# A change to a kernel

A Trainium2 kernel in raw Bass. Each change is traced through the code before it is run; then its result is given, and at the end why.

## The inputs

From the reference program:

~~~python
kernel_name = 'mk_adaln_ffn_d1_seqx_r8_0ed05b'
~~~

The reference program's inputs, by name, type and shape:

~~~text
x: float32 [2, 512, 128]
cond_512: float32 [2, 64]
L0_cond_down_project: float32 [128, 32]
L0_cond_down_gamma: float32 [64, 32]
L0_cond_down_beta: float32 [64, 32]
L0_cond_up_project: float32 [32, 128]
L0_cond_up_gamma: float32 [64, 128]
L0_cond_up_beta: float32 [64, 128]
L0_ffn_gate_W: float32 [8, 128]
L0_ffn_w1_e: float32 [8, 128, 512]
L0_ffn_w3_e: float32 [8, 128, 512]
L0_ffn_w2_e: float32 [8, 512, 128]
L0_ffn_w1_s: float32 [8, 128, 64]
L0_ffn_w3_s: float32 [8, 128, 64]
L0_ffn_w2_s: float32 [8, 64, 128]
~~~

## The kernel

This version passes the check below.

~~~python
from contextlib import ExitStack
import concourse.bass as bass
from concourse import mybir
F32 = mybir.dt.float32
F32R = mybir.dt.float32r
BF16 = mybir.dt.bfloat16
I32 = mybir.dt.int32
U32 = mybir.dt.uint32
ALU = mybir.AluOpType
ACT = mybir.ActivationFunctionType
AX = mybir.AxisListType.X
P = 128
TOPK = 2
RING = 4
AHEAD = 3
RAW = 4
def build(nc, x_cols, params, w13, w2, out, B):
    D, T = x_cols.shape
    S = T // B
    TT = T // P
    TB = S // P
    E = w13.shape[1] - 1
    F = w13.shape[2] // 2
    FC = F // P
    H = 32
    C = 64
    SHARED = E
    UNITS = B * FC
    NT = TOPK * TT + E - 1
    NTP = NT + NT % 2
    PAIRS = TOPK * TT
    ALPHA = 0.5
    GATE_SHARED = ALPHA / E
    MODS = 2 * H + 2 * D
    AT_MODS, AT_COND, AT_DOWN, AT_UP = 0, MODS, MODS + B, MODS + B + H
    AT_GATE = AT_UP + D
    assert D == P and S == F == 512 and UNITS == 8 and NT == 23 and AT_GATE + E == params.shape[1]
    with ExitStack() as ctx:
        def sb(name, shape, dt=F32):
            return ctx.enter_context(nc.sbuf_tensor(name, shape, dt))
        def psum(name, shape, dt=F32):
            return ctx.enter_context(nc.psum_tensor(name, shape, dt))
        def sem(name):
            return ctx.enter_context(nc.semaphore(name))
        x2_rows = nc.dram_tensor("x2_rows", [T, 2 * D], F32R, kind="Internal").ap()
        sum_b = nc.dram_tensor("sum_b", [T + P, D], F32, kind="Internal").ap()
        sums = [out, sum_b]
        raw = sb("raw", [P, RAW, 3 * F])
        w13_hi = sb("w13_hi", [P, E + 1, 2 * F], F32R)
        w13_lo = sb("w13_lo", [P, E + 1, 2 * F], F32R)
        w2_parts = sb("w2_parts", [P, E + 1, FC, 2, D], F32R)
        pr = sb("pr", [P, params.shape[1]])
        xT = sb("xT", [P, T])
        cond_wide = sb("cond_wide", [C, B, P])
        w_down = sb("w_down", [P, B, H])
        w_up = sb("w_up", [H, B, D])
        small = sb("small", [P, T])
        inner = small[0:H]
        yT = small[:, 0:S]
        x2T = sb("x2T", [P, T])
        x2h = sb("x2h", [P, T], F32R)
        x2l = sb("x2l", [P, T], F32R)
        x2_parts = sb("x2_parts", [P, TT, 2, D], F32R)
        ident = sb("ident", [P, P])
        ident_r = sb("ident_r", [P, P], F32R)
        zeros = sb("zeros", [P, D])
        warm = sb("warm", [P, 512], BF16)
        desc = sb("desc", [P, E])
        thresholds = sb("thresholds", [P, TT])
        tile_iota = sb("tile_iota", [P, NTP])
        slot_iota = sb("slot_iota", [P, P])
        token_iota = sb("token_iota", [P, TT])
        dump_row = sb("dump_row", [P, 1])
        before = sb("before", [P, P], BF16)
        ones = sb("ones", [P, P], BF16)
        top = sb("top", [P, TOPK, TT])
        below = sb("below", [P, TOPK, TT, E])
        left = sb("left", [P, TT, E])
        cand = sb("cand", [P, TT, E])
        best = sb("best", [P, TT])
        chosen = sb("chosen", [P, TOPK, TT, E])
        sel = sb("sel", [P, TT, E], BF16)
        exps = sb("exps", [P, TT, E])
        exp_second = sb("exp_second", [P, TT])
        total = sb("total", [P, TT])
        gates = sb("gates", [P, TOPK, TT])
        filled = sb("filled", [P, E, TT])
        base = sb("base", [P, 4, 4 + E])
        place = sb("place", [P, TT, E])
        place_of = sb("place_of", [P, TOPK, TT, E])
        pos_f = sb("pos_f", [P, PAIRS])
        pos = sb("pos", [P, PAIRS], I32)
        in_tile = sb("in_tile", [P, PAIRS], I32)
        tile_at = sb("tile_at", [P, PAIRS], I32)
        hot_slot = x2_parts[:].rearrange("p j k d -> p (j k) d")
        hot_tile = sb("hot_tile", [P, PAIRS, NTP])
        payload = sb("payload", [P, PAIRS, 3], F32R)
        spread = sb("spread", [P, PAIRS, 3, NTP], F32R)
        slot_info = sb("slot_info", [P, 3, NTP])
        passed = sb("passed", [P, NTP, E])
        expert_of = sb("expert_of", [P, NTP])
        empty = sb("empty", [P, NTP])
        src_idx = sb("src_idx", [P, NTP], U32)
        dst_idx = sb("dst_idx", [P, NTP], U32)
        slot_gate = sb("slot_gate", [P, NTP])
        tile_expert = sb("tile_expert", [P, NTP], I32)
        xg = sb("xg", [P, RING, 2 * D], F32R)
        xs = sb("xs", [P, 2, 2, P], F32R)
        silu = sb("silu", [P, 2, F])
        h = sb("h", [P, 2, F])
        hh = sb("hh", [P, 2, F], F32R)
        hl = sb("hl", [P, 2, F], F32R)
        y_main = small[:, S:S + 2 * D].rearrange("p (s d) -> p s d", s=2)
        y = small[:, S + 2 * D:S + 4 * D].rearrange("p (s d) -> p s d", s=2)
        shared_rows = x2T[:].rearrange("p (j d) -> p j d", d=D)
        gu = psum("gu", [P, 4, 512])
        hT = psum("hT", [P, 2, 512])
        y_end = {NT - 2: gu[:, 2 + NT % 2], NT - 1: gu[:, NT % 2]}
        px = psum("px", [P, 512])
        py = psum("py", [P, 512])
        params_in, x_in = sem("params_in"), sem("x_in")
        w13_in = [sem(f"w13_in{r}") for r in range(RAW)]
        w2_in = [sem(f"w2_in{r}") for r in range(RAW)]
        consts, consts_step, warm_ready = sem("consts"), sem("consts_step"), sem("warm_ready")
        hi_done = sem("hi_done")
        lo_vector, lo_pool = sem("lo_vector"), sem("lo_pool")
        cond_ready, mods_done, scaled = sem("cond_ready"), sem("mods_done"), sem("scaled")
        down_ready, up_ready = sem("down_ready"), sem("up_ready")
        inner_done, relu_done, adapted = sem("inner_done"), sem("relu_done"), sem("adapted")
        x2_done, x2h_done, x2l_done = sem("x2_done"), sem("x2h_done"), sem("x2l_done")
        rows_turned, rows_done, x2_stored = sem("rows_turned"), sem("rows_done"), sem("x2_stored")
        step_done, gate_done, slot_done = sem("step_done"), sem("gate_done"), sem("slot_done")
        logits_done, below_done, second_done, exps_done = (
            sem("logits_done"), sem("below_done"), sem("second_done"), sem("exps_done"))
        sel_done, places_done, hot_done, dispatched = (
            sem("sel_done"), sem("places_done"), sem("hot_done"), sem("dispatched"))
        src_ready, dst_ready, experts_ready = sem("src_ready"), sem("dst_ready"), sem("experts_ready")
        g_done, u_done, silu_done, h_done = sem("g_done"), sem("u_done"), sem("silu_done"), sem("h_done")
        hh_done, hl_done = sem("hh_done"), sem("hl_done")
        unit_added = sem("unit_added")
        yT_copied, y_turned, shared_done = sem("yT_copied"), sem("y_turned"), sem("shared_done")
        gathered = [sem(f"gathered{r}") for r in range(RING)]
        scattered = [sem(f"scattered{s}") for s in range(2)]
        xT_done, xs_done, hT_done, y_done, y_main_done, y_out = (
            sem("xT_done"), sem("xs_done"), sem("hT_done"), sem("y_done"), sem("y_main_done"), sem("y_out"))
        sums_set, zeros_set, merged = sem("sums_set"), sem("zeros_set"), sem("merged")
        block = ctx.enter_context(nc.Block())
        def expert_at(n):
            return SHARED if n == 0 else n - 1
        def lo_count(n):
            if n in LO_ON_POOL:
                return lo_pool, 2 * (LO_ON_POOL.index(n) + 1)
            return lo_vector, 2 * sum(m not in LO_ON_POOL for m in range(n + 1))
        def w2_raw(r):
            return raw[:, r, 2 * F:3 * F].rearrange("p (c d) -> p c d", c=FC)
        def tile_loop(eng, first, last, step):
            rounds = (last - first + 1) // RING
            with eng.Fori(0, rounds) as i:
                for k in range(RING):
                    step(RING * i + (first + k), i + (first + k) // RING, (first + k) % RING)
            for t in range(first + RING * rounds, last + 1):
                step(t, t // RING, t % RING)
        @block.sync
        def _(sp):
            sp.dma_start(pr[:], params).then_inc(params_in, 16)
            sp.dma_start(xT[:], x_cols).then_inc(x_in, 16)
            for n in range(E + 1):
                e, r = expert_at(n), n % RAW
                if n >= RAW:
                    split_by, count = lo_count(n - RAW)
                    sp.wait_ge(split_by, count)
                sp.dma_start(raw[:, r, 0:2 * F], w13[:, e]).then_inc(w13_in[r], 16)
                sp.dma_start(raw[:, r, 2 * F:3 * F], w2[:, e]).then_inc(w2_in[r], 16)
                if n == 2:
                    sp.wait_ge(consts, 1)
                    sp.dma_start(out[T:T + P], zeros[:]).then_inc(zeros_set, 16)
                    sp.dma_start(sum_b.rearrange("(a p) d -> p a d", p=P),
                                 zeros[:].unsqueeze(1).to_broadcast([P, TT + 1, D])).then_inc(zeros_set, 16)
                for b in range(B if n == SUMS_AFTER else 0):
                    sp.wait_ge(shared_done, b + 1)
                    sp.dma_start(out[S * b:S * b + S].rearrange("(j p) d -> p j d", p=P),
                                 shared_rows[:, TB * b:TB * b + TB]).then_inc(sums_set, 16)
                for b in range(B if n == STORE_AFTER else 0):
                    sp.wait_ge(rows_done, b + 1)
                    sp.dma_start(x2_rows.rearrange("(j p) d -> p j d", p=P)[:, TB * b:TB * b + TB].bitcast(F32),
                                 x2_parts[:, TB * b:TB * b + TB].rearrange("p j k d -> p j (k d)").bitcast(F32)
                                 ).then_inc(x2_stored, 16)
            sp.wait_ge(sums_set, 16 * B)
            sp.wait_ge(zeros_set, 16 * 2)
            sp.wait_ge(x2_stored, 16 * B)
        @block.gpsimd
        def _(pool):
            nc.gpsimd.memset(warm[:], 0.0).then_inc(warm_ready, 1)
            nc.gpsimd.memset(ident[:], 0.0).then_inc(consts_step, 1)
            nc.gpsimd.memset(before[:], 0.0).then_inc(consts_step, 1)
            nc.gpsimd.memset(ones[:], 1.0).then_inc(consts_step, 1)
            pool.wait_ge(consts_step, 3)
            nc.gpsimd.affine_select(out=ident[:], in_=ident[:], compare_op=ALU.not_equal, fill=1.0,
                                    base=0, pattern=[[-1, P]], channel_multiplier=1).then_inc(consts_step, 1)
            nc.gpsimd.affine_select(out=before[:], in_=before[:], compare_op=ALU.is_ge, fill=1.0,
                                    base=0, pattern=[[-1, P]], channel_multiplier=1).then_inc(consts_step, 1)
            pool.wait_ge(consts_step, 5)
            nc.gpsimd.tensor_copy(ident_r[:], ident[:]).then_inc(consts_step, 1)
            for ap, pattern, start, per_partition in (
                (desc[:], [[-1, E]], E, 0),
                (thresholds[:], [[P, TT]], 0, 0),
                (tile_iota[:], [[1, NTP]], 0, 0),
                (slot_iota[:], [[1, P]], 0, 0),
                (token_iota[:], [[P, TT]], 1, 1),
                (dump_row[:], [[0, 1]], T + 1, 1),
            ):
                nc.gpsimd.iota(ap, pattern=pattern, base=start, channel_multiplier=per_partition,
                               allow_small_or_imprecise_dtypes=True).then_inc(consts_step, 1)
            nc.gpsimd.memset(zeros[:], 0.0).then_inc(consts_step, 1)
            pool.wait_ge(consts_step, 13)
            for k in range(TOPK):
                nc.gpsimd.tensor_copy(payload[:, TT * k:TT * k + TT, 0], token_iota[:]).then_inc(consts_step, 1)
            pool.wait_ge(consts_step, 15)
            nc.gpsimd.memset(thresholds[:, 0:1], -1.0).then_inc(consts, 1)
            def weights_lo(n, part):
                e, r = expert_at(n), n % RAW
                pool.wait_ge(hi_done, 2 * n + part + 1)
                if part == 0:
                    nc.gpsimd.tensor_tensor(w13_lo[:, e], raw[:, r, 0:2 * F], w13_hi[:, e].bitcast(F32),
                                            ALU.subtract).then_inc(lo_pool, 1)
                else:
                    nc.gpsimd.tensor_tensor(w2_parts[:, e, :, 1], w2_raw(r), w2_parts[:, e, :, 0].bitcast(F32),
                                            ALU.subtract).then_inc(lo_pool, 1)
            def unit_lo(u):
                pool.wait_ge(hh_done, u + 1)
                nc.gpsimd.tensor_tensor(hl[:, u % 2], h[:, u % 2], hh[:, u % 2].bitcast(F32),
                                        ALU.subtract).then_inc(hl_done, 1)
            for n in (0, 1):
                weights_lo(n, 0)
                weights_lo(n, 1)
            unit_lo(0)
            unit_lo(1)
            unit_lo(2)
            weights_lo(2, 0)
            unit_lo(3)
            def gather(t):
                if t >= RING:
                    pool.wait_ge(xT_done, t - RING + 1)
                nc.gpsimd.indirect_dma_start(
                    out=xg[:, t % RING], out_offset=None, in_=x2_rows,
                    in_offset=bass.IndirectOffsetOnAxis(ap=src_idx[:, t:t + 1], axis=0),
                ).then_inc(gathered[t % RING], 16)
            def scatter_add(t):
                pool.wait_ge(y_out, t + 1)
                if t >= 2:
                    pool.wait_ge(scattered[t % 2], 16 * (t // 2))
                nc.gpsimd.indirect_dma_start(
                    out=sums[t % 2], out_offset=bass.IndirectOffsetOnAxis(ap=dst_idx[:, t:t + 1], axis=0),
                    in_=y[:, t % 2], in_offset=None, compute_op=ALU.add,
                ).then_inc(scattered[t % 2], 16)
            pool.wait_ge(x2_stored, 16 * B)
            pool.wait_ge(src_ready, 1)
            gather(0)
            gather(1)
            weights_lo(2, 1)
            weights_lo(4, 0)
            gather(2)
            gather(3)
            weights_lo(4, 1)
            for t in range(4, RING + AHEAD - 1):
                gather(t)
            weights_lo(6, 0)
            gather(RING + AHEAD - 1)
            weights_lo(6, 1)
            pool.wait_ge(dst_ready, 1)
            pool.wait_ge(zeros_set, 16 * 2)
            pool.wait_ge(sums_set, 16 * B)
            for t in range(NT):
                if t + RING + AHEAD < NT:
                    gather(t + RING + AHEAD)
                scatter_add(t)
            pool.wait_ge(scattered[0], 16 * ((NT + 1) // 2))
            pool.wait_ge(scattered[1], 16 * (NT // 2))
            pool.dma_start(out[0:T], sum_b[0:T], accum_op=ALU.add,
                           max_dma_last_dim=8192).then_inc(merged, 16)
            pool.wait_ge(merged, 16)
        @block.scalar
        def _(act):
            def weights_hi(n, part):
                e, r = expert_at(n), n % RAW
                if part == 0:
                    act.wait_ge(w13_in[r], 16 * (n // RAW + 1))
                    nc.scalar.activation(w13_hi[:, e], raw[:, r, 0:2 * F], ACT.Copy).then_inc(hi_done, 1)
                else:
                    act.wait_ge(w2_in[r], 16 * (n // RAW + 1))
                    nc.scalar.activation(w2_parts[:, e, :, 0], w2_raw(r), ACT.Copy).then_inc(hi_done, 1)
            def silu_g(n, s):
                act.wait_ge(g_done, n + 1)
                nc.scalar.activation(silu[:, s], gu[:, s], ACT.Silu).then_inc(silu_done, 1)
            def rows_out(b):
                act.wait_ge(rows_turned, b + 1)
                nc.scalar.activation(x2_parts[:, TB * b:TB * b + TB].rearrange("p j k d -> p (j k d)"),
                                     hT[:].rearrange("p k c -> p (k c)"), ACT.Copy).then_inc(rows_done, 1)
            def unit_hi(u):
                act.wait_ge(h_done, u + 1)
                if u >= 2:
                    act.wait_ge(unit_added, u - 1)
                nc.scalar.activation(hh[:, u % 2], h[:, u % 2], ACT.Copy).then_inc(hh_done, 1)
            def shared_out(b):
                act.wait_ge(y_turned, b + 1)
                nc.scalar.activation(shared_rows[:, TB * b:TB * b + TB].rearrange("p j d -> p (j d)"), py[:],
                                     ACT.Copy).then_inc(shared_done, 1)
            weights_hi(0, 0)
            weights_hi(0, 1)
            for b in range(B):
                act.wait_ge(x2_done, b + 1)
                nc.scalar.activation(x2h[:, S * b:S * b + S], x2T[:, S * b:S * b + S], ACT.Copy).then_inc(x2h_done, 1)
            weights_hi(1, 0)
            weights_hi(1, 1)
            act.wait_ge(below_done, 1)
            nc.scalar.activation(exps[:], below[:, 0], ACT.Exp).then_inc(exps_done, 1)
            silu_g(0, 0)
            rows_out(0)
            unit_hi(0)
            silu_g(1, 1)
            rows_out(1)
            for u in range(2, UNITS):
                if u < SILU_FIRST_FROM:
                    unit_hi(u - 1)
                    silu_g(u, u % 2)
                else:
                    silu_g(u, u % 2)
                    if u == UNITS - 1:
                        weights_hi(5, 0)
                    unit_hi(u - 1)
                if u in (2, 3, 4):
                    weights_hi(u, 0)
                    weights_hi(u, 1)
            def split_x(t, s):
                act.wait_ge(xT_done, t + 1)
                nc.scalar.activation(xs[:, s].rearrange("p k q -> p (k q)"), px[:, 0:2 * P],
                                     ACT.Copy).then_inc(xs_done, 1)
            def split_h(t, s):
                act.wait_ge(hT_done, t + 1)
                nc.scalar.activation(hh[:, s], hT[:, s], ACT.Copy).then_inc(hh_done, 1)
            def y_first(t, s, acc=py):
                act.wait_ge(y_done, t + 1)
                nc.scalar.activation(y_main[:, s], acc[:, 0:D], ACT.Copy).then_inc(y_main_done, 1)
            split_x(0, 0)
            unit_hi(UNITS - 1)
            shared_out(0)
            def step(t, turn, r):
                s = r % 2
                silu_g(UNITS + t, s)
                split_x(t + 1, 1 - s)
                if not isinstance(t, int) or t >= 1:
                    split_h(t - 1, 1 - s)
                if not isinstance(t, int) or t >= 2:
                    y_first(t - 2, s)
            for t in range(LOOP_FROM):
                step(t, t // RING, t % RING)
                if t == 1:
                    shared_out(1)
                for n, part in HI_AFTER_TILE.get(t, ()):
                    weights_hi(n, part)
            tile_loop(act, LOOP_FROM, NT - 2, step)
            silu_g(UNITS + NT - 1, (NT - 1) % 2)
            split_h(NT - 2, (NT - 2) % 2)
            y_first(NT - 3, (NT - 3) % 2)
            split_h(NT - 1, (NT - 1) % 2)
            y_first(NT - 2, (NT - 2) % 2, y_end[NT - 2])
            y_first(NT - 1, (NT - 1) % 2, y_end[NT - 1])
        @block.vector
        def _(dve):
            tt, ts, stt = nc.vector.tensor_tensor, nc.vector.tensor_scalar, nc.vector.scalar_tensor_tensor
            reduce = nc.vector.tensor_reduce
            steps, gate_steps, slot_steps = [0], [0], [0]
            def gate_step(ins):
                gate_steps[0] += 1
                ins.then_inc(gate_done, 1)
            def slot_step(ins):
                slot_steps[0] += 1
                ins.then_inc(slot_done, 1)
            def step_on(ins, wait=True):
                steps[0] += 1
                ins.then_inc(step_done, 1)
                if wait:
                    dve.wait_ge(step_done, steps[0])
            def wide(a):
                return a.unsqueeze(2).to_broadcast([P, TT, E])
            def weights_lo(n, part):
                e, r = expert_at(n), n % RAW
                dve.wait_ge(hi_done, 2 * n + part + 1)
                if part == 0:
                    tt(w13_lo[:, e], raw[:, r, 0:2 * F], w13_hi[:, e].bitcast(F32), ALU.subtract).then_inc(lo_vector, 1)
                else:
                    tt(w2_parts[:, e, :, 1], w2_raw(r), w2_parts[:, e, :, 0].bitcast(F32),
                       ALU.subtract).then_inc(lo_vector, 1)
            def unit_mix(u):
                dve.wait_ge(u_done, u + 1)
                dve.wait_ge(silu_done, u + 1)
                if u >= 2:
                    dve.wait_ge(hl_done, u - 1)
                stt(h[:, u % 2], silu[:, u % 2], GATE_SHARED, gu[:, 2 + u % 2], ALU.mult, ALU.mult).then_inc(h_done, 1)
            def unit_lo(u):
                dve.wait_ge(hh_done, u + 1)
                dve.wait_ge(hl_done, u)
                tt(hl[:, u % 2], h[:, u % 2], hh[:, u % 2].bitcast(F32), ALU.subtract).then_inc(hl_done, 1)
            def yT_out(b):
                dve.wait_ge(unit_added, FC * (b + 1))
                if b:
                    dve.wait_ge(y_turned, b)
                tt(yT, hT[:, b], xT[:, S * b:S * b + S], ALU.add).then_inc(yT_copied, 1)
            dve.wait_ge(params_in, 16)
            nc.vector.tensor_copy(cond_wide[:], pr[0:C, AT_COND:AT_COND + B].unsqueeze(2).to_broadcast([C, B, P])
                                  ).then_inc(cond_ready, 1)
            dve.wait_ge(mods_done, 1)
            tt(w_down[:], gu[:, 2:4, 0:H], pr[:, AT_DOWN:AT_DOWN + H].unsqueeze(1).to_broadcast([P, B, H]),
               ALU.mult).then_inc(scaled, 1)
            step_on(nc.vector.memset(base[:], 0.0), wait=False)
            dve.wait_ge(scaled, 1)
            tt(w_down[:], w_down[:], gu[:, 2:4, H:2 * H], ALU.add).then_inc(down_ready, 1)
            dve.wait_ge(mods_done, 2)
            tt(w_up[:], gu[0:H, 0:2, 2 * H:2 * H + D], pr[0:H, AT_UP:AT_UP + D].unsqueeze(1).to_broadcast([H, B, D]),
               ALU.mult).then_inc(scaled, 1)
            dve.wait_ge(scaled, 2)
            tt(w_up[:], w_up[:], gu[0:H, 0:2, 2 * H + D:2 * H + 2 * D], ALU.add).then_inc(up_ready, 1)
            for b in range(B):
                dve.wait_ge(inner_done, b + 1)
                ts(inner[:, S * b:S * b + S], gu[0:H, 2 + b], 0.0, None, ALU.max).then_inc(relu_done, 1)
            dve.wait_ge(x_in, 16)
            for b in range(B):
                dve.wait_ge(adapted, b + 1)
                tt(x2T[:, S * b:S * b + S], hT[:, b], xT[:, S * b:S * b + S], ALU.add).then_inc(x2_done, 1)
            for b in range(B):
                dve.wait_ge(x2h_done, b + 1)
                tt(x2l[:, S * b:S * b + S], x2T[:, S * b:S * b + S], x2h[:, S * b:S * b + S].bitcast(F32),
                   ALU.subtract).then_inc(x2l_done, 1)
            dve.wait_ge(consts, 1)
            desc_w = desc[:].unsqueeze(1).to_broadcast([P, TT, E])
            def pick(k, logits, signal):
                step_on(reduce(top[:, k], logits, AX, ALU.max))
                tt(below[:, k], logits, wide(top[:, k]), ALU.subtract).then_inc(signal, 1)
                dve.wait_ge(signal, 1)
                step_on(stt(cand[:], below[:, k], 0.0, desc_w, ALU.is_equal, ALU.mult))
                step_on(reduce(best[:], cand[:], AX, ALU.max))
                step_on(tt(chosen[:, k], cand[:], wide(best[:]), ALU.is_equal))
            dve.wait_ge(logits_done, 1)
            pick(0, px[:, 0:TT * E].rearrange("p (j e) -> p j e", e=E), below_done)
            step_on(stt(left[:], chosen[:, 0], -1e30, below[:, 0], ALU.mult, ALU.add))
            pick(1, left[:], second_done)
            tt(sel[:], chosen[:, 0], chosen[:, 1], ALU.add).then_inc(sel_done, 1)
            unit_mix(0)
            dve.wait_ge(exps_done, 1)
            gate_step(reduce(total[:], exps[:], AX, ALU.add))
            gate_step(tt(left[:], exps[:], chosen[:, 1], ALU.mult))
            dve.wait_ge(places_done, 1)
            slot_step(tt(filled[:], px[:, TT * E:TT * E + E].unsqueeze(2).to_broadcast([P, E, TT]),
                         thresholds[:].unsqueeze(1).to_broadcast([P, E, TT]), ALU.is_gt))
            dve.wait_ge(gate_done, gate_steps[0])
            gate_step(nc.vector.reciprocal(total[:], total[:]))
            gate_step(reduce(exp_second[:], left[:], AX, ALU.add))
            dve.wait_ge(slot_done, slot_steps[0])
            slot_step(reduce(base[:, 0, 4:], filled[:], AX, ALU.add))
            dve.wait_ge(gate_done, gate_steps[0])
            gate_step(ts(gates[:, 0], total[:], 1.0 - ALPHA, None, ALU.mult))
            dve.wait_ge(slot_done, slot_steps[0])
            slot_step(tt(base[:, 1, 4:], base[:, 0, 4:], base[:, 0, 3:3 + E], ALU.add))
            gate_step(stt(gates[:, 1], total[:], 1.0 - ALPHA, exp_second[:], ALU.mult, ALU.mult))
            dve.wait_ge(slot_done, slot_steps[0])
            slot_step(tt(base[:, 2, 4:], base[:, 1, 4:], base[:, 1, 2:2 + E], ALU.add))
            dve.wait_ge(gate_done, gate_steps[0])
            flat_gates = gates[:].rearrange("p k j -> p (k j)")
            gate_step(nc.vector.tensor_copy(payload[:, :, 1], flat_gates))
            dve.wait_ge(slot_done, slot_steps[0])
            slot_step(tt(base[:, 3, 4:], base[:, 2, 4:], base[:, 2, 0:E], ALU.add))
            dve.wait_ge(gate_done, gate_steps[0])
            gate_step(tt(payload[:, :, 2], flat_gates, payload[:, :, 1].bitcast(F32), ALU.subtract))
            dve.wait_ge(slot_done, slot_steps[0])
            slot_step(stt(place[:], base[:, 3, 3:3 + E].unsqueeze(1).to_broadcast([P, TT, E]), float(P),
                          px[:, 0:TT * E].rearrange("p (j e) -> p j e", e=E), ALU.mult, ALU.add))
            unit_mix(1)
            dve.wait_ge(slot_done, slot_steps[0])
            slot_step(tt(place_of[:], chosen[:], place[:].unsqueeze(1).to_broadcast([P, TOPK, TT, E]), ALU.mult))
            dve.wait_ge(slot_done, slot_steps[0])
            slot_step(reduce(pos_f[:], place_of[:].rearrange("p k j e -> p (k j) e"), AX, ALU.add))
            dve.wait_ge(slot_done, slot_steps[0])
            slot_step(nc.vector.tensor_copy(pos[:], pos_f[:]))
            dve.wait_ge(slot_done, slot_steps[0])
            slot_step(ts(tile_at[:], pos[:], P.bit_length() - 1, None, ALU.logical_shift_right))
            slot_step(ts(in_tile[:], pos[:], P - 1, None, ALU.bitwise_and))
            dve.wait_ge(slot_done, slot_steps[0])
            slot_step(tt(hot_tile[:], tile_at[:].unsqueeze(2).to_broadcast([P, PAIRS, NTP]),
                         tile_iota[:].unsqueeze(1).to_broadcast([P, PAIRS, NTP]), ALU.is_equal))
            unit_mix(2)
            dve.wait_ge(gate_done, gate_steps[0])
            dve.wait_ge(slot_done, slot_steps[0])
            slot_step(tt(spread[:], hot_tile[:].unsqueeze(2).to_broadcast([P, PAIRS, 3, NTP]),
                         payload[:].bitcast(F32).unsqueeze(3).to_broadcast([P, PAIRS, 3, NTP]), ALU.mult))
            dve.wait_ge(x2_stored, 16 * B)
            for k in range(TOPK):
                tt(hot_slot[:, TT * k:TT * k + TT], in_tile[:, TT * k:TT * k + TT].unsqueeze(2).to_broadcast([P, TT, P]),
                   slot_iota[:].unsqueeze(1).to_broadcast([P, TT, P]), ALU.is_equal).then_inc(hot_done, 1)
                if k == 0:
                    unit_mix(3)
            step_on(tt(passed[:], tile_iota[:].unsqueeze(2).to_broadcast([P, NTP, E]),
                       base[:, 3, 4:].unsqueeze(1).to_broadcast([P, NTP, E]), ALU.is_ge))
            step_on(reduce(expert_of[:], passed[:], AX, ALU.add))
            ts(tile_expert[:], expert_of[:], float(E - 1), None, ALU.min).then_inc(experts_ready, 1)
            unit_mix(4)
            dve.wait_ge(dispatched, 1)
            step_on(nc.vector.tensor_copy(slot_info[:], px[:, 0:3 * NTP].rearrange("p (c t) -> p c t", c=3)))
            ts(src_idx[:], slot_info[:, 0], -1.0, 0.0, ALU.add, ALU.max).then_inc(src_ready, 1)
            step_on(tt(slot_gate[:], slot_info[:, 1], slot_info[:, 2], ALU.add), wait=False)
            step_on(ts(empty[:], slot_info[:, 0], 0.0, dump_row[:, 0:1], ALU.is_equal, ALU.mult))
            stt(dst_idx[:], slot_info[:, 0], -1.0, empty[:], ALU.add, ALU.add).then_inc(dst_ready, 1)
            for u in range(5, UNITS):
                unit_mix(u)
                unit_lo(u - 1)
                if u == YT_AFTER:
                    yT_out(0)
            unit_lo(UNITS - 1)
            def mix(t, s):
                dve.wait_ge(u_done, UNITS + t + 1)
                dve.wait_ge(silu_done, UNITS + t + 1)
                stt(h[:, s], silu[:, s], slot_gate[:, bass.ds(t, 1)], gu[:, 2 + s], ALU.mult,
                    ALU.mult).then_inc(h_done, 1)
            def split_h(t, s):
                dve.wait_ge(hh_done, UNITS + t + 1)
                tt(hl[:, s], hT[:, s], hh[:, s].bitcast(F32), ALU.subtract).then_inc(hl_done, 1)
            def y_rows(t, s, sent, acc=py):
                dve.wait_ge(y_main_done, t + 1)
                if sent is not None:
                    dve.wait_ge(scattered[s], 16 * sent)
                tt(y[:, s], y_main[:, s], acc[:, D:2 * D], ALU.add).then_inc(y_out, 1)
            def step(t, turn, r):
                s = r % 2
                mix(t, s)
                if not isinstance(t, int) or t >= 1:
                    split_h(t - 1, 1 - s)
                if not isinstance(t, int) or t >= 4:
                    y_rows(t - 2, s, RING // 2 * turn + r // 2 - 1)
                elif t >= 2:
                    y_rows(t - 2, s, None)
            for t in range(LOOP_FROM):
                step(t, t // RING, t % RING)
                for n, part in LO_AFTER_TILE.get(t, ()):
                    weights_lo(n, part)
                if t == 0:
                    yT_out(1)
            tile_loop(dve, LOOP_FROM, NT - 1, step)
            split_h(NT - 1, (NT - 1) % 2)
            y_rows(NT - 2, (NT - 2) % 2, (NT - 2) // 2, y_end[NT - 2])
            y_rows(NT - 1, (NT - 1) % 2, (NT - 1) // 2, y_end[NT - 1])
        @block.tensor
        def _(pe):
            mm = nc.tensor.matmul
            def busy(count):
                for _ in range(count):
                    mm(py[:], warm[:, 0:P], warm[:], start=True, stop=True)
            pe.wait_ge(warm_ready, 1)
            busy(WARM)
            pe.wait_ge(cond_ready, 1)
            for bank, part in ((2, slice(0, 2 * H)), (0, slice(2 * H, MODS))):
                for b in range(B):
                    i = mm(gu[:, bank + b, part], cond_wide[:, b], pr[0:C, part], start=True, stop=True)
                i.then_inc(mods_done, 1)
                busy(WARM_MODS)
            pe.wait_ge(x_in, 16)
            pe.wait_ge(down_ready, 1)
            for b in range(B):
                mm(gu[0:H, 2 + b], w_down[:, b], xT[:, S * b:S * b + S], start=True, stop=True).then_inc(inner_done, 1)
            pe.wait_ge(up_ready, 1)
            for b in range(B):
                pe.wait_ge(relu_done, b + 1)
                mm(hT[:, b], w_up[:, b], inner[:, S * b:S * b + S], start=True, stop=True).then_inc(adapted, 1)
            for j in range(TT):
                if j % TB == 0:
                    busy(WARM_LOGITS)
                pe.wait_ge(x2_done, j // TB + 1)
                i = mm(px[:, E * j:E * j + E], x2T[:, P * j:P * j + P], pr[:, AT_GATE:AT_GATE + E],
                       start=True, stop=True)
            i.then_inc(logits_done, 1)
            def unit1(u):
                b, c, s = u // FC, u % FC, u % 2
                pe.wait_ge(x2l_done, b + 1)
                if u >= 2:
                    pe.wait_ge(h_done, u - 1)
                tokens = slice(S * b, S * b + S)
                for part, done in ((0, g_done), (1, u_done)):
                    cols = slice(F * part + P * c, F * part + P * c + P)
                    acc = gu[:, 2 * part + s]
                    mm(acc, w13_hi[:, SHARED, cols], x2h[:, tokens], start=True, stop=False)
                    mm(acc, w13_hi[:, SHARED, cols], x2l[:, tokens], start=False, stop=False)
                    mm(acc, w13_lo[:, SHARED, cols], x2h[:, tokens], start=False, stop=True).then_inc(done, 1)
            def unit2(u):
                b, c, s = u // FC, u % FC, u % 2
                pe.wait_ge(hl_done, u + 1)
                hi, lo = w2_parts[:, SHARED, c, 0], w2_parts[:, SHARED, c, 1]
                mm(hT[:, b], hi, hh[:, s], start=(c == 0), stop=False)
                mm(hT[:, b], lo, hh[:, s], start=False, stop=False)
                mm(hT[:, b], hi, hl[:, s], start=False, stop=(c == FC - 1)).then_inc(unit_added, 1)
            def turn_y(b):
                pe.wait_ge(yT_copied, b + 1)
                if b:
                    pe.wait_ge(shared_done, b)
                for j in range(TB):
                    i = nc.tensor.transpose(py[:, P * j:P * j + P], yT[:, P * j:P * j + P], ident[:])
                i.then_inc(y_turned, 1)
            def turn_rows(b):
                pe.wait_ge(x2l_done, b + 1)
                if b:
                    pe.wait_ge(rows_done, b)
                for j in range(TB):
                    for k, part in enumerate((x2h, x2l)):
                        i = nc.tensor.transpose(
                            hT[:, j // 2, 256 * (j % 2) + P * k:256 * (j % 2) + P * k + P].bitcast(F32R),
                            part[:, S * b + P * j:S * b + P * j + P], ident_r[:])
                i.then_inc(rows_turned, 1)
            pe.wait_ge(consts, 1)
            split_by, count = lo_count(0)
            pe.wait_ge(split_by, count)
            turn_rows(0)
            unit1(0)
            pe.wait_ge(sel_done, 1)
            places = px[:, 0:TT * E].rearrange("p (j e) -> p j e", e=E)
            mm(places, before[:], sel[:], start=True, stop=False)
            for by in range(1, TT):
                mm(places[:, by:], ones[:], sel[:, 0:TT - by], start=False, stop=(by == TT - 1))
            for j in range(TT):
                i = mm(px[:, TT * E:TT * E + E], ones[:], sel[:, j], start=(j == 0), stop=(j == TT - 1))
            i.then_inc(places_done, 1)
            turn_rows(1)
            unit1(1)
            unit1(2)
            pe.wait_ge(rows_done, B)
            unit2(0)
            unit1(3)
            unit2(1)
            unit1(4)
            unit2(2)
            for n in range(PAIRS):
                pe.wait_ge(hot_done, n // TT + 1)
                i = mm(px[:, 0:3 * NTP], hot_slot[:, n], spread[:, n].rearrange("p c t -> p (c t)"),
                       start=(n == 0), stop=(n == PAIRS - 1))
                if n == TT - 1:
                    unit1(5)
            i.then_inc(dispatched, 1)
            unit2(3)
            unit1(6)
            unit1(7)
            unit2(4)
            def transpose_x(t, turn, r):
                pe.wait_ge(gathered[r], 16 * (turn + 1))
                for k in range(2):
                    i = nc.tensor.transpose(px[:, P * k:P * k + P].bitcast(F32R), xg[:, r, P * k:P * k + P], ident_r[:])
                i.then_inc(xT_done, 1)
            expert = [pe.alloc_register(f"expert{r}") for r in range(RING)]
            def load_expert(t, r):
                pe.reg_load(expert[r], tile_expert[0:1, bass.ds(t, 1)])
            def layer1(t, r, load=True):
                e, s = pe.snap(expert[r], min_val=0, max_val=E), r % 2
                pe.wait_ge(xs_done, t + 1)
                for part, done in ((0, g_done), (1, u_done)):
                    if part and load:
                        load_expert(t + 1, (r + 1) % RING)
                    acc = gu[:, 2 * part + s]
                    cols = slice(part * F, part * F + F)
                    mm(acc, xs[:, s, 0], w13_hi[:, bass.ds(e, 1), cols], start=True, stop=False)
                    mm(acc, xs[:, s, 0], w13_lo[:, bass.ds(e, 1), cols], start=False, stop=False)
                    mm(acc, xs[:, s, 1], w13_hi[:, bass.ds(e, 1), cols], start=False, stop=True).then_inc(done, 1)
            def transpose_h(t, s):
                pe.wait_ge(h_done, UNITS + t + 1)
                for c in range(FC):
                    i = nc.tensor.transpose(hT[:, s, P * c:P * c + P], h[:, s, P * c:P * c + P], ident[:])
                i.then_inc(hT_done, 1)
            def layer2(t, r, first=False, acc=py):
                e, s = pe.snap(expert[r], min_val=0, max_val=E), r % 2
                pe.wait_ge(hl_done, UNITS + t + 1)
                if first:
                    pe.wait_ge(shared_done, B)
                elif acc is py:
                    pe.wait_ge(y_out, t)
                for c in range(FC):
                    f = slice(P * c, P * c + P)
                    mm(acc[:, 0:2 * D], hh[:, s, f],
                       w2_parts[:, bass.ds(e, 1), c].rearrange("p e k d -> p (e k d)"), start=(c == 0), stop=False)
                    i = mm(acc[:, 0:D], hl[:, s, f],
                           w2_parts[:, bass.ds(e, 1), c, 0].rearrange("p e d -> p (e d)"),
                           start=False, stop=(c == FC - 1))
                i.then_inc(y_done, 1)
            def step(t, turn, r):
                layer1(t, r)
                if not isinstance(t, int) or t >= 1:
                    transpose_x(t + 1, turn + (r + 1) // RING, (r + 1) % RING)
                    transpose_h(t - 1, (r + 1) % 2)
                if not isinstance(t, int) or t >= 2:
                    layer2(t - 2, (r + 2) % RING, first=isinstance(t, int) and t == 2)
            pe.wait_ge(src_ready, 1)
            transpose_x(0, 0, 0)
            unit2(5)
            turn_y(0)
            pe.wait_ge(experts_ready, 1)
            load_expert(0, 0)
            pe.wait_ge(h_done, UNITS - 1)
            for t in range(LOOP_FROM):
                split_by, count = lo_count(t)
                pe.wait_ge(split_by, count)
                split_by, count = lo_count(t + 1)
                pe.wait_ge(split_by, count - 1)
                step(t, t // RING, t % RING)
                if t == 0:
                    transpose_x(1, 0, 1)
                    unit2(UNITS - 2)
                    unit2(UNITS - 1)
                    pe.wait_ge(h_done, UNITS)
                if t == 1:
                    turn_y(1)
            split_by, count = lo_count(E)
            pe.wait_ge(split_by, count)
            tile_loop(pe, LOOP_FROM, NT - 2, step)
            layer1(NT - 1, (NT - 1) % RING, load=False)
            transpose_h(NT - 2, (NT - 2) % 2)
            layer2(NT - 3, (NT - 3) % RING)
            transpose_h(NT - 1, (NT - 1) % 2)
            layer2(NT - 2, (NT - 2) % RING, acc=y_end[NT - 2])
            layer2(NT - 1, (NT - 1) % RING, acc=y_end[NT - 1])
WARM, WARM_MODS, WARM_LOGITS = 9, 1, 1
STORE_AFTER, SUMS_AFTER = 4, 7
YT_AFTER = 6
SILU_FIRST_FROM = 6
LOOP_FROM = 8
LO_ON_POOL = (0, 1, 2, 4, 6)
HI_AFTER_TILE = {0: ((5, 1), (6, 0)), 1: ((6, 1),), 2: ((7, 0),), 3: ((7, 1),), 4: ((8, 0),), 5: ((8, 1),)}
LO_AFTER_TILE = {0: ((3, 0), (3, 1)), 1: ((5, 0),), 2: ((5, 1),), 3: ((7, 0),), 4: ((7, 1),), 5: ((8, 0),), 6: ((8, 1),)}
def kernel(**inputs):
    import numpy as np
    import concourse.bacc as bacc
    from concourse.bass_utils import run_bass_kernel_spmd
    given = {k: np.asarray(v) for k, v in inputs.items()}
    x = given["x"]
    B, S, D = x.shape
    E, _, F = given["L0_ffn_w1_e"].shape
    w1_s, w3_s, w2_s = (given["L0_ffn_" + n] for n in ("w1_s", "w3_s", "w2_s"))
    w1 = np.concatenate([given["L0_ffn_w1_e"].transpose(1, 0, 2), w1_s.transpose(1, 0, 2).reshape(D, 1, F)], axis=1)
    w3 = np.concatenate([given["L0_ffn_w3_e"].transpose(1, 0, 2), w3_s.transpose(1, 0, 2).reshape(D, 1, F)], axis=1)
    w2 = np.concatenate([given["L0_ffn_w2_e"], w2_s.reshape(1, F, D)], axis=0)
    small = [np.concatenate([given["L0_cond_" + n] for n in ("down_gamma", "down_beta", "up_gamma", "up_beta")], axis=1),
             given["cond_512"].T, given["L0_cond_down_project"], given["L0_cond_up_project"], given["L0_ffn_gate_W"].T]
    params = np.concatenate([np.pad(a, ((0, 128 - a.shape[0]), (0, 0))) for a in small], axis=1)
    laid = {
        "x_cols": x.reshape(B * S, D).T,
        "params": params,
        "w13": np.concatenate([w1, w3], axis=2),
        "w2": w2.reshape(E + 1, F // 128, 128, D).transpose(2, 0, 1, 3).reshape(128, E + 1, F // 128 * D),
    }
    nc = bacc.Bacc("TRN2", target_bir_lowering=False, num_devices=1)
    arrays, args = {}, []
    for name, a in laid.items():
        a = np.ascontiguousarray(a)
        arrays["in_" + name] = a
        args.append(nc.dram_tensor("in_" + name, a.shape, mybir.dt.from_np(a.dtype), kind="ExternalInput").ap())
    args.append(nc.dram_tensor("out_0", (B * S + 128, D), F32, kind="ExternalOutput").ap())
    build(nc, *args, B)
    result = run_bass_kernel_spmd(nc, [arrays], core_ids=[0]).results[0]["out_0"]
    return result[:B * S].reshape(B, S, D)
~~~

## The check

Each version is built for the chip and then run in the instruction-level simulator with its race detector on. The run must end, and the outputs must be finite and agree with the reference within bounds. A version can fail by a data race, a semaphore race, a deadlock, NaN or inf, wrong values, a read of memory that it has not written, or a refusal by the build. The simulator fills memory that was never written with NaN and refuses most reads of bytes that still belong to an earlier tile.

## Change 1, to the kernel above

~~~diff
--- before.py
+++ after.py
@@ -144,6 +144,7 @@
         xT_done, xs_done, hT_done, y_done, y_main_done, y_out = (
             sem("xT_done"), sem("xs_done"), sem("hT_done"), sem("y_done"), sem("y_main_done"), sem("y_out"))
         sums_set, zeros_set, merged = sem("sums_set"), sem("zeros_set"), sem("merged")
+        HALVES = ((slice(0, F // 2), hT[:, (NT - 1) % 2]), (slice(F // 2, F), px))
         block = ctx.enter_context(nc.Block())
         def expert_at(n):
             return SHARED if n == 0 else n - 1
@@ -335,9 +336,10 @@
                 act.wait_ge(xT_done, t + 1)
                 nc.scalar.activation(xs[:, s].rearrange("p k q -> p (k q)"), px[:, 0:2 * P],
                                      ACT.Copy).then_inc(xs_done, 1)
-            def split_h(t, s):
-                act.wait_ge(hT_done, t + 1)
-                nc.scalar.activation(hh[:, s], hT[:, s], ACT.Copy).then_inc(hh_done, 1)
+            def split_h(t, s, half=0, cols=slice(0, F), turned=None):
+                act.wait_ge(hT_done, t + 1 + half)
+                turned = hT[:, s] if turned is None else turned
+                nc.scalar.activation(hh[:, s, cols], turned[:, cols], ACT.Copy).then_inc(hh_done, 1)
             def y_first(t, s, acc=py):
                 act.wait_ge(y_done, t + 1)
                 nc.scalar.activation(y_main[:, s], acc[:, 0:D], ACT.Copy).then_inc(y_main_done, 1)
@@ -362,7 +364,8 @@
             silu_g(UNITS + NT - 1, (NT - 1) % 2)
             split_h(NT - 2, (NT - 2) % 2)
             y_first(NT - 3, (NT - 3) % 2)
-            split_h(NT - 1, (NT - 1) % 2)
+            for half, (cols, turned) in enumerate(HALVES):
+                split_h(NT - 1, (NT - 1) % 2, half, cols, turned)
             y_first(NT - 2, (NT - 2) % 2, y_end[NT - 2])
             y_first(NT - 1, (NT - 1) % 2, y_end[NT - 1])
         @block.vector
@@ -520,9 +523,10 @@
                 dve.wait_ge(silu_done, UNITS + t + 1)
                 stt(h[:, s], silu[:, s], slot_gate[:, bass.ds(t, 1)], gu[:, 2 + s], ALU.mult,
                     ALU.mult).then_inc(h_done, 1)
-            def split_h(t, s):
-                dve.wait_ge(hh_done, UNITS + t + 1)
-                tt(hl[:, s], hT[:, s], hh[:, s].bitcast(F32), ALU.subtract).then_inc(hl_done, 1)
+            def split_h(t, s, half=0, cols=slice(0, F), turned=None):
+                dve.wait_ge(hh_done, UNITS + t + 1 + half)
+                turned = hT[:, s] if turned is None else turned
+                tt(hl[:, s, cols], turned[:, cols], hh[:, s, cols].bitcast(F32), ALU.subtract).then_inc(hl_done, 1)
             def y_rows(t, s, sent, acc=py):
                 dve.wait_ge(y_main_done, t + 1)
                 if sent is not None:
@@ -544,7 +548,8 @@
                 if t == 0:
                     yT_out(1)
             tile_loop(dve, LOOP_FROM, NT - 1, step)
-            split_h(NT - 1, (NT - 1) % 2)
+            for half, (cols, turned) in enumerate(HALVES):
+                split_h(NT - 1, (NT - 1) % 2, half, cols, turned)
             y_rows(NT - 2, (NT - 2) % 2, (NT - 2) // 2, y_end[NT - 2])
             y_rows(NT - 1, (NT - 1) % 2, (NT - 1) // 2, y_end[NT - 1])
         @block.tensor
@@ -664,12 +669,15 @@
                     mm(acc, xs[:, s, 0], w13_hi[:, bass.ds(e, 1), cols], start=True, stop=False)
                     mm(acc, xs[:, s, 0], w13_lo[:, bass.ds(e, 1), cols], start=False, stop=False)
                     mm(acc, xs[:, s, 1], w13_hi[:, bass.ds(e, 1), cols], start=False, stop=True).then_inc(done, 1)
-            def transpose_h(t, s):
+            def transpose_h(t, s, halves=False):
                 pe.wait_ge(h_done, UNITS + t + 1)
                 for c in range(FC):
-                    i = nc.tensor.transpose(hT[:, s, P * c:P * c + P], h[:, s, P * c:P * c + P], ident[:])
+                    turned = HALVES[c // (FC // 2)][1] if halves else hT[:, s]
+                    i = nc.tensor.transpose(turned[:, P * c:P * c + P], h[:, s, P * c:P * c + P], ident[:])
+                    if halves and c == FC // 2 - 1:
+                        i.then_inc(hT_done, 1)
                 i.then_inc(hT_done, 1)
-            def layer2(t, r, first=False, acc=py):
+            def layer2(t, r, first=False, acc=py, halves=False):
                 e, s = pe.snap(expert[r], min_val=0, max_val=E), r % 2
                 pe.wait_ge(hl_done, UNITS + t + 1)
                 if first:
@@ -677,6 +685,8 @@
                 elif acc is py:
                     pe.wait_ge(y_out, t)
                 for c in range(FC):
+                    if halves and c == FC // 2:
+                        pe.wait_ge(hl_done, UNITS + t + 2)
                     f = slice(P * c, P * c + P)
                     mm(acc[:, 0:2 * D], hh[:, s, f],
                        w2_parts[:, bass.ds(e, 1), c].rearrange("p e k d -> p (e k d)"), start=(c == 0), stop=False)
@@ -717,9 +727,9 @@
             layer1(NT - 1, (NT - 1) % RING, load=False)
             transpose_h(NT - 2, (NT - 2) % 2)
             layer2(NT - 3, (NT - 3) % RING)
-            transpose_h(NT - 1, (NT - 1) % 2)
+            transpose_h(NT - 1, (NT - 1) % 2, halves=True)
             layer2(NT - 2, (NT - 2) % RING, acc=y_end[NT - 2])
-            layer2(NT - 1, (NT - 1) % RING, acc=y_end[NT - 1])
+            layer2(NT - 1, (NT - 1) % RING, acc=y_end[NT - 1], halves=True)
 WARM, WARM_MODS, WARM_LOGITS = 9, 1, 1
 STORE_AFTER, SUMS_AFTER = 4, 7
 YT_AFTER = 6
~~~

### Trace

1. The diff, hunk by hunk.
- New tuple `HALVES`: (columns 0:256, `hT[:, (NT - 1) % 2]`) and (columns 256:512, `px`). NT = 23, so the first bank is `hT[:, 0]`.
- Scalar `split_h` gains `half`, `cols` and `turned`. It waits on `hT_done`, writes part of `hh[:, s]` and increments `hh_done`.
- Scalar tail: the last `split_h` becomes two calls.
- Vector `split_h` gets the same parameters. It waits on `hh_done`, writes part of `hl[:, s]` and increments `hl_done`.
- Vector tail: two calls.
- Tensor `transpose_h` gains `halves`, which changes the target bank and adds an `hT_done` increment at c = 1.
- `layer2` gains `halves`, with a second `hl_done` wait at c = 2.
- Tensor tail: tile 22 uses `halves=True` in both functions.

2. Do ordinary tiles keep their behaviour? With the defaults, `act.wait_ge(hT_done, t + 1 + half)` is t + 1, `cols` is 0:512 and `turned` is `hT[:, s]`. In `transpose_h`, `turned[:, P * c:P * c + P]` on `hT[:, s]` names the same bytes as before. The added increment is guarded by `if halves and c == FC // 2 - 1`. At t = 0, `hT_done` becomes 1 and the scalar waits for 1. At t = 10 the values are 11 and 11. In loop tiles `t` is an expression and `s` a Python int, so adding `half` = 0 changes no count. Unchanged.

3. Names and shapes. `HALVES` is built after `hT`, `px`, `F` and `NT`, and before the engine functions run. FC = 4, so `HALVES[c // (FC // 2)][1]` gives `hT[:, 0]` for c = 0, 1 and `px` for c = 2, 3. The transposes write `hT[:, 0]` columns 0:128 and 128:256, then `px` columns 256:384 and 384:512. The readers use `turned[:, cols]` with 0:256 on `hT[:, 0]` and 256:512 on `px`. Every column read is written under the same name. `px` is [P, 512] fp32, one 2 KiB bank, so 512 columns stay in bounds. Slicing a view again is also what `acc[:, 0:D]` does on a `gu` view. No shadowing: `cols` in `layer1` and `unit1` is local to each function.

4. `hT_done` counts. `transpose_h(21, ...)` leaves 22. For tile 22, c = 1 gives 23 and the line after the loop gives 24. Scalar waits: 22 + 1 + 0 = 23, then 24. All increments come from the tensor engine, whose matmuls complete in program order according to the Trainium skill's TensorE page. A value of 23 therefore means that both transposes of the first half have landed.

5. `hh_done` and `hl_done` counts. After the 8 units and tiles 0..21, `hh_done` is 30. The two scalar calls give 31 and 32. The vector waits for 8 + 22 + 1 = 31, then 32. `hl_done` is 30 after `split_h(21)`, then 31 and 32. `layer2(21)` waits for 30. `layer2(22)` waits for 31 at entry, and at c = 2 for `UNITS + t + 2` = 32. Each of these increments comes from one strict-FIFO engine in this phase, and nothing waits later on a larger value. Could half 1 be counted before half 0? The vector issues half 0 first, and ScalarE and VectorE queues are strict FIFO, so the wait for 31 is met by half 0.

6. Is `px` free when c = 2 writes it? Its last writer was `transpose_x(22)`, issued in tensor `step(21)`. Its last reader is `split_x(22)`, issued in scalar `step(21)`, which increments `xs_done` to 23. Tensor `layer1(22)` contains `pe.wait_ge(xs_done, t + 1)`, that is 23, and `transpose_h(22)` follows it. So the scalar read of the bank has completed before the tensor engine writes it. Older vector reads of `px` (placement and `slot_info`) precede `src_ready`, awaited before `transpose_x(0)`. No `transpose_x(23)` exists, because the loop ends at t = 21. The bank is free.

7. Is `hT[:, 0]` free? Its previous contents are tile 20, read by the scalar (`hh_done` 29) and then by the vector (`hl_done` 29). `layer2(20)` waits for `UNITS + 20 + 1` = 29 and is issued before `transpose_h(22)`. Closed by that wait.

8. Bank collisions, which the Trainium skill's PSUM page makes a matter of bank and quadrant rather than address. After `hT_done` = 23 the scalar reads `hT[:, 0]` while the tensor engine writes `px`: different banks. The tensor engine does not return to `hT[:, 0]`; it goes on to `gu[:, 3]` and then `gu[:, 1]`. Scalar half 1 reads `px` only after 24, when the tensor writes to `px` are over. Vector half 0 reads `hT[:, 0]` after `hh_done` = 31, when the scalar has finished with that bank; the scalar may be in `px` meanwhile, another bank. Vector half 1 reads `px` after 32, when the scalar has left it. Two halves kept in a single bank would have collided here; two banks do not.

9. Halves of `hh` and `hl`. The last readers of `hh[:, 0]` and `hl[:, 0]` are the matmuls of `layer2(20)`, which precede `transpose_h(22)` on the tensor queue. The scalar writes `hh` only after 23, and the vector writes `hl` only after `hh_done` 31, so both follow those reads. In `layer2(22)`, c = 0 and c = 1 read columns 0:256, complete at 31. The scalar and vector may then be writing columns 256:512: disjoint bytes. At c = 2 the wait for 32 covers `hl` half 1 directly and `hh` half 1 through the vector's own wait on 32.

10. Does the pause inside the accumulation group in `gu[:, 1]` let someone in? `y_end[22]` is `gu[:, 23 % 2]` = bank 1, and `y_end[21]` is `gu[:, 3]`. While bank 1 is open, `y_first(21)` and `y_rows(21)` read bank 3. `y_first(22)` needs `y_done` = 23, which comes only after c = 3. The last silu of tile 21 read bank 1 before `h_done` for tile 21, awaited by `transpose_h(21)`. `start=(c == 0)` fires once, so the wait splits nothing.

11. Stale bits in `px`: can a transpose add to old data there? These transposes have the form already used repeatedly in the `hT` and `py` banks, with fp32 in and fp32 out. `px` itself held repeated transposes of tiles 0..22 in columns 0:256, and its columns 256:512 were last touched by the dispatch matmul group. The PSUM page says a write with the first-matmul flag overwrites; `hT` is reused for each tile after being written by matmuls, and needs just that overwrite to be right. The same call to `nc.tensor.transpose` sets the flags here.

12. Operand legality. The vector subtract takes one PSUM input (`turned`) and one SBUF input (`hh`). The scalar copy reads PSUM in fp32. The transposes write fp32 from fp32 `h`. All starts are on partition 0 and word-aligned.

13. Cycles. Tensor: `transpose_h(22)` needs only `h_done` 31, from `mix(22)`, which depends on `layer1(22)`. It issues both halves without waiting between them. Scalar halves need 23 and 24; vector halves need 31 and 32. `layer2(21)` needs 30, given by vector `split_h(21)` before the tail. The scalar's `y_first(21)` comes after both halves, and neither half needs `y_done` 22. The vector's `y_rows(20)` needs `y_first(20)`, placed before the halves on the scalar. No circle.

14. Weighing. No fault was met. The riskiest new access is the transpose into `px[:, 256:512]`, closed by `pe.wait_ge(xs_done, t + 1)` in `layer1(22)`. Next is the split read of `hh` and `hl`, closed by `pe.wait_ge(hl_done, UNITS + t + 2)`. The forecast is that the version passes.

Verdict before the run: it passes the check (chance of passing: 94 in 100).

### Result

The version passed the check.

## Why change 1 passed

A near version failed with a data race:

~~~text
PsumBankConflict: PSUM bank conflict (core 0): DVE READ(hT) and the earlier Activation READ(hT) both use PSUM bank 4, partitions 0-31, and nothing orders them: the earlier instruction is Activation instruction #132 and engine DVE is only synchronized with Activation instructions through #131.
Prior Instruction I-594 : ACT Activation wait:S[hT_done]>=23 out=[dt.float32r@hh_set+256:[[1024, 128], [1, 256]]] in=[dt.float32@hT_set+256:[[1024, 128], [1, 256]], 0, 1, 0] func=ActivationFunctionType.Copy  update:S[hh_done]++1
[cut]
~~~

From that version to this one (the hunks that bear on the fault; 3 others are left out):

~~~diff
--- before.py
+++ after.py
@@ -145,5 +145,5 @@
             sem("xT_done"), sem("xs_done"), sem("hT_done"), sem("y_done"), sem("y_main_done"), sem("y_out"))
         sums_set, zeros_set, merged = sem("sums_set"), sem("zeros_set"), sem("merged")
-        HALVES = (slice(0, F // 2), slice(F // 2, F))
+        HALVES = ((slice(0, F // 2), hT[:, (NT - 1) % 2]), (slice(F // 2, F), px))
         block = ctx.enter_context(nc.Block())
         def expert_at(n):
@@ -337,7 +337,8 @@
                 nc.scalar.activation(xs[:, s].rearrange("p k q -> p (k q)"), px[:, 0:2 * P],
                                      ACT.Copy).then_inc(xs_done, 1)
-            def split_h(t, s, cols=slice(0, F)):
-                act.wait_ge(hT_done, t + 1)
-                nc.scalar.activation(hh[:, s, cols], hT[:, s, cols], ACT.Copy).then_inc(hh_done, 1)
+            def split_h(t, s, half=0, cols=slice(0, F), turned=None):
+                act.wait_ge(hT_done, t + 1 + half)
+                turned = hT[:, s] if turned is None else turned
+                nc.scalar.activation(hh[:, s, cols], turned[:, cols], ACT.Copy).then_inc(hh_done, 1)
             def y_first(t, s, acc=py):
                 act.wait_ge(y_done, t + 1)
@@ -523,7 +524,8 @@
                 stt(h[:, s], silu[:, s], slot_gate[:, bass.ds(t, 1)], gu[:, 2 + s], ALU.mult,
                     ALU.mult).then_inc(h_done, 1)
-            def split_h(t, s, half=0, cols=slice(0, F)):
+            def split_h(t, s, half=0, cols=slice(0, F), turned=None):
                 dve.wait_ge(hh_done, UNITS + t + 1 + half)
-                tt(hl[:, s, cols], hT[:, s, cols], hh[:, s, cols].bitcast(F32), ALU.subtract).then_inc(hl_done, 1)
+                turned = hT[:, s] if turned is None else turned
+                tt(hl[:, s, cols], turned[:, cols], hh[:, s, cols].bitcast(F32), ALU.subtract).then_inc(hl_done, 1)
             def y_rows(t, s, sent, acc=py):
                 dve.wait_ge(y_main_done, t + 1)
@@ -668,8 +670,11 @@
                     mm(acc, xs[:, s, 0], w13_lo[:, bass.ds(e, 1), cols], start=False, stop=False)
                     mm(acc, xs[:, s, 1], w13_hi[:, bass.ds(e, 1), cols], start=False, stop=True).then_inc(done, 1)
-            def transpose_h(t, s):
+            def transpose_h(t, s, halves=False):
                 pe.wait_ge(h_done, UNITS + t + 1)
                 for c in range(FC):
-                    i = nc.tensor.transpose(hT[:, s, P * c:P * c + P], h[:, s, P * c:P * c + P], ident[:])
+                    turned = HALVES[c // (FC // 2)][1] if halves else hT[:, s]
+                    i = nc.tensor.transpose(turned[:, P * c:P * c + P], h[:, s, P * c:P * c + P], ident[:])
+                    if halves and c == FC // 2 - 1:
+                        i.then_inc(hT_done, 1)
                 i.then_inc(hT_done, 1)
             def layer2(t, r, first=False, acc=py, halves=False):
~~~

The easiest place to break is the overlap of the two halves of tile 22. Vector half 0 waits only for `hh_done` 31, so scalar half 1 may still be reading. `HALVES` now puts half 1 in `px` and leaves half 0 in `hT[:, 0]`, so the two reads use different PSUM banks.

In the near version both halves were columns of `hT[:, s]`. Its message shows that case. Activation #132 (I-594) waits for `hT_done` 23 and copies from `hT_set+256` to `hh_set+256`, which is scalar half 1. DVE is synchronized only through #131, which fits vector half 0 (likely, as the DVE instruction is cut). The columns are disjoint, but both reads use bank 4.

The rule is in the message and on the Trainium skill's PSUM page: two engines on one bank and quadrant need an order, reads against reads included.

With two banks, `transpose_h` can also signal after c = 1 (`hT_done` 23) and write `px` while the scalar engine reads `hT[:, 0]`. `act.wait_ge(hT_done, t + 1 + half)` keeps scalar half 1 off `px` until 24. `px` is free by then: `layer1(22)` waits for `xs_done` 23, which `split_x(22)` sends, before `transpose_h(22)` is issued.

The trace in hindsight. The forecast was right. Step 8 decided it and named the near version's collision; step 6 closed the reuse of `px`.

Step 11 is false in "its columns 256:512 were last touched by the dispatch matmul group". That group writes `px[:, 0:3 * NTP]`, which is 0:72 for NTP = 24. The logits and places use 0:64 and the counts 64:72, and `transpose_x` uses 0:256. No earlier instruction writes columns 256:512, so the new transposes are their first writers.

Step 11's claim that `nc.tensor.transpose` sets the flags rests on a builder that is not printed. The simulator pass settles that the values come out right there; the chip was not run.

To carry over. When one PSUM tile's evacuation is split so that two engines work on different halves at once, check that the halves lie in different banks or quadrants, not merely in different columns, and that a borrowed bank's last reader is awaited before its first new write.
